# A change to a kernel

A Trainium2 kernel in raw Bass. Each change is traced through the code before it is run; then its result is given, and at the end why.

## The inputs

The reference program's inputs, by name, type and shape:

~~~text
x: float32 [8, 256, 512]
ctx_2048: float32 [8, 256, 512]
mask_Bx1x2048_bf1: bool [8, 1, 512]
L0_xattn_Wq: float32 [256, 256]
L0_xattn_bq: float32 [256]
L0_xattn_Wk: float32 [256, 256]
L0_xattn_bk: float32 [256]
L0_xattn_Wv: float32 [256, 256]
L0_xattn_bv: float32 [256]
L1_xattn_ln1_w: float32 [512]
L1_xattn_ln1_b: float32 [512]
L1_xattn_ln2_w: float32 [512]
L1_xattn_ln2_b: float32 [512]
L1_xattn_maa_x: float32 [512]
L1_xattn_maa_w1: float32 [512, 160]
L1_xattn_maa_w2: float32 [5, 32, 512]
L1_xattn_maa_stack: float32 [1, 5, 512]
L1_xattn_time_decay: float32 [512]
L1_xattn_td_w1: float32 [512, 64]
L1_xattn_td_w2: float32 [64, 512]
L1_xattn_u: float32 [32, 16, 1]
L1_xattn_Wr: float32 [512, 512]
L1_xattn_Wk: float32 [512, 512]
L1_xattn_Wv: float32 [512, 512]
L1_xattn_Wg: float32 [512, 512]
L1_xattn_Wo: float32 [512, 512]
L1_xattn_gn_w: float32 [512]
L1_xattn_gn_b: float32 [512]
L1_xattn_ffn_maa_k: float32 [512]
L1_xattn_ffn_maa_r: float32 [512]
L1_xattn_Wfk: float32 [512, 512]
L1_xattn_Wfr: float32 [512, 512]
L1_xattn_Wfv: float32 [512, 512]
L2_xattn_ln1_scale: float32 [512]
L2_xattn_ln1_offset: float32 [512]
L2_xattn_wq1: float32 [512, 2048]
L2_xattn_bq1: float32 [2048]
L2_xattn_wk1: float32 [512, 2048]
L2_xattn_bk1: float32 [2048]
L2_xattn_wv1: float32 [512, 2048]
L2_xattn_bv1: float32 [2048]
L2_xattn_wo1: float32 [2048, 512]
L2_xattn_bo1: float32 [512]
L2_xattn_bias_k1: float32 [1, 1, 16, 128]
L2_xattn_bias_v1: float32 [1, 1, 16, 128]
L2_xattn_ln2_scale: float32 [512]
L2_xattn_ln2_offset: float32 [512]
L2_xattn_wq2: float32 [512, 2048]
L2_xattn_bq2: float32 [2048]
L2_xattn_wk2: float32 [512, 2048]
L2_xattn_bk2: float32 [2048]
L2_xattn_wv2: float32 [512, 2048]
L2_xattn_bv2: float32 [2048]
L2_xattn_wo2: float32 [2048, 512]
L2_xattn_bo2: float32 [512]
L2_xattn_bias_k2: float32 [1, 1, 16, 128]
L2_xattn_bias_v2: float32 [1, 1, 16, 128]
L2_xattn_ln_mlp_scale: float32 [512]
L2_xattn_ln_mlp_offset: float32 [512]
L2_xattn_w_fc1: float32 [512, 2048]
L2_xattn_b_fc1: float32 [2048]
L2_xattn_w_fc2: float32 [2048, 512]
L2_xattn_b_fc2: float32 [512]
L3_xattn_theta_w: float32 [128, 256]
L3_xattn_theta_b: float32 [128]
L3_xattn_phi_w: float32 [128, 256]
L3_xattn_phi_b: float32 [128]
L3_xattn_g_w: float32 [128, 256]
L3_xattn_g_b: float32 [128]
L3_xattn_w_w: float32 [256, 128]
L3_xattn_w_b: float32 [256]
L3_xattn_bn_gamma: float32 [256]
L3_xattn_bn_beta: float32 [256]
L3_xattn_bn_mean: float32 [256]
L3_xattn_bn_var: float32 [256]
~~~

## The kernel

This version passes the check below. Parts that the changes do not touch are left out, as marked.

~~~python
from contextlib import ExitStack
import concourse.bass as bass
from concourse import mybir
B, L, E = 8, 256, 512
P = 128
EC = E // P
LC = L // P
LN_EPS = 1e-5
H0, D0 = 16, L // 16
G0 = 4
HG = H0 // G0
CG = HG * D0
# ... lines 13 to 24 left out
AHEAD = 128
# ... lines 26 to 28 left out
def layer0(nc, x, xT, ctx, mask_row, mask_col, wqk, qkb, aug, wv, bv, mask_sel, ident_in, x1T):
    with ExitStack() as stack:
        def sb(name, shape, dt=F32):
            return stack.enter_context(nc.sbuf_tensor("a_" + name, shape, dt))
        sems = []
        def sem(name):
            sems.append(nc.alloc_semaphore("a_" + name))
            return sems[-1]
        def dma_sem(name):
            return stack.enter_context(nc.semaphore("a_" + name))
# ... lines 39 to 62 left out
        XQ = sb("xq", [P, EC, L])
# ... lines 64 to 84 left out
        OUT = XQ
# ... lines 86 to 97 left out
        out_free, out_stored, passed, out_ready = sem("out_free"), dma_sem("out_stored"), sem("passed"), sem("out_ready")
# ... lines 99 to 104 left out
        def after(b, g, by=1):
# ... lines 106 to 253 left out
        def _(pe):
# ... lines 255 to 297 left out
            def maxima(b, g, m, bank=BM, waited=0):
# ... lines 299 to 304 left out
                for a in range(2):
                    rows = head_rows(p, a)
# ... lines 307 to 312 left out
            def scores(b, g, n):
# ... lines 314 to 321 left out
                for i, (keys, queries) in enumerate(((KH, QH), (KH, QL), (KL, QH))):
                    for a in range(2):
                        rows = head_rows(p, a)
# ... lines 325 to 430 left out
        def _(act):
            act.wait_ge(memset_done, 1 + AHEAD)
            def queries(b, g):
                it = b * G0 + g
                act.wait_ge(q_ps, it + 1 + AHEAD)
                act.activation(QH[:, g, :], ps[:, BX, :], ACT.Identity, bias=QKB[:, 0, g:g + 1]).then_inc(qh_ready, 1)
            def keys(b, g):
                it = b * G0 + g
                act.wait_ge(k_ps, it + 1 + AHEAD)
                act.activation(KH[:, g, :], ps[:, BX, :], ACT.Identity, bias=QKB[:, 1, g:g + 1]).then_inc(kh_ready, 1)
# ... lines 441 to 445 left out
            def cut_c(b):
                act.activation(CH[:, :, :], C[:, :, :], ACT.Copy).then_inc(xc_high, 1)
# ... lines 448 to 452 left out
            def take_pair(b, g, p):
# ... lines 454 to 456 left out
                act.activation(OT[:, p, :], ps[:, BO, :], ACT.Copy).then_inc(ot_ready, 1)
# ... lines 458 to 516 left out
        def _(dve):
            def mask_rows(b):
                dve.wait_ge(inputs_in, (b + 1) * N_IN + AHEAD)
                dve.wait_ge(k_ps, b * G0 + AHEAD)
                dve.tensor_scalar(MBRR[:, :], M8R[:, :], -NEG, NEG, ALU.mult, ALU.add).then_inc(mask_ready, 1)
# ... lines 522 to 535 left out
            def queries(b, g):
                it = b * G0 + g
                dve.wait_ge(qh_ready, it + 1 + AHEAD)
                dve.scalar_tensor_tensor(QL[:, g, :], ps[:, BX, :], QKB[:, 0, g:g + 1], QH[:, g, :], ALU.add, ALU.subtract).then_inc(ql_ready, 1)
            def keys(b, g):
                it = b * G0 + g
                dve.wait_ge(kh_ready, it + 1 + AHEAD)
                dve.scalar_tensor_tensor(KL[:, g, :], ps[:, BX, :], QKB[:, 1, g:g + 1], KH[:, g, :], ALU.add, ALU.subtract).then_inc(kl_ready, 1)
# ... lines 544 to 566 left out
            def take_values(b, half):
# ... lines 568 to 570 left out
                dve.tensor_tensor(VS[:, 2 * half:2 * half + 2, :], ps[:, BX, :].rearrange("p (c m) -> p c m", c=2),
                                  BVB[:, :].unsqueeze(1).broadcast_to([P, 2, L]), ALU.add).then_inc(vs_ready, 1)
            def mask_x(b):
                dve.wait_ge(stats_x_in, (b + 1) * N_STATS + AHEAD)
                dve.wait_ge(out_ready, b + AHEAD)
# ... lines 576 to 657 left out
(V_LN1W, V_LN1B, V_LN2W, V_LN2B, V_MAAX, V_STACK, V_TD, V_U, V_GNW, V_GNB, V_FK, V_FR) = \
# ... lines 659 to 661 left out
MIX_K, MIX_W, MIX_V, MIX_R, MIX_G = range(5)
MIXES = (MIX_K, MIX_R, MIX_W, MIX_V, MIX_G)
def layer1(nc, x1T, prevs, s0, vecs, w8, maa_w1, maa_w2, td_w1, td_w2, selv, selg, blk, bmc, bb, x2T):
    with ExitStack() as stack:
        def sb(name, shape, dt=F32):
            return stack.enter_context(nc.sbuf_tensor("b_" + name, shape, dt))
        sems = []
        def sem(name):
            sems.append(nc.alloc_semaphore("b_" + name))
            return sems[-1]
        def dma_sem(name):
            return stack.enter_context(nc.semaphore("b_" + name))
        QUADS = EC * 4
        STEPS = EC * S1
# ... lines 676 to 688 left out
        VEC = sb("vec", [P, NV1, EC])
# ... lines 690 to 694 left out
        XB = sb("xb", [P, EC, L])
        XCA = sb("xca", [P, EC, L])
        ZA = sb("za", [P, EC, L])
        XPA = sb("xpa", [P, EC, L + 1])
        SXA = sb("sxa", [P, EC, L])
        SDA = sb("sda", [P, L])
        XF = sb("xf", [P, 2, EC, L])
# ... lines 702 to 707 left out
        VX = sb("vx", [P, 2, 2, EC, L], F32R)
        GT = sb("gt", [P, 2, EC, L])
        OG = sb("og", [P, 2, EC, L])
        SB = sb("sb", [P, 3, 4, L + 1])
        SQB = sb("sqb", [P, EC, L])
        ZB = sb("zb", [P, EC, L])
        XPB = sb("xpb", [P, EC, L + 1])
        SXB = sb("sxb", [P, EC, L])
# ... lines 716 to 722 stand in the diff
        def half(bank, i):
            return ps[:, bank, (i % 2) * L:(i % 2 + 1) * L]
        def both(bank):
            return ps[:, bank, :].rearrange("p (c t) -> p c t", c=2)
        def spread_bank(quad, s):
            return SPREAD + 2 * (quad % 2) + s // 2
        consts_in, w1_in, pv_in, memset_done, sel_ready, bo_ready = [sem(n) for n in ("consts_in", "w1_in", "pv_in", "memset_done", "sel_ready", "bo_ready")]
# ... lines 730 to 749 stand in the diff
        def stages(b):
            return (b if 0 <= b < B else None), (b + 1 if b + 1 < B else None), (b - 1 if b >= 1 else None)
        def at(n, first, count, every=1):
            i, r = divmod(n - first, every)
            return i if r == 0 and 0 <= i < count else None
        def mix_at(n, lag):
            for e, first in enumerate(MIX_AT):
                for i in range(2):
                    if n == first + 2 * i + lag:
                        return e, i
            return None
        @block.sync
        def _(sp):
# ... lines 763 to 774 left out
            for t in range(1, B + 2):
                if t < B:
                    sp.wait_ge(a_xc, t + AHEAD)
                    sp.dma_start(XA[:, :, :], x1T[t]).then_inc(x_in, 16)
                    if t > 1:
                        sp.wait_ge(s_ready, (t - 1) * QUADS + AHEAD)
                        sp.wait_ge(first_in, (t - 1) * QUADS + AHEAD)
                    sp.dma_start(S0[:, t % 2], s0[t]).then_inc(s0_in[t % 2], 16)
                post = t - 2
                if post >= 0:
                    if post > 0:
                        sp.wait_ge(out_ready, post + AHEAD)
                        sp.dma_start(x2T[post - 1], OUT[:, :, :]).then_inc(out_stored, 16)
                    sp.dma_start(XB[:, :, :], x1T[post]).then_inc(res_in, 16)
            sp.wait_ge(out_ready, B + AHEAD)
            sp.dma_start(x2T[B - 1], OUT[:, :, :]).then_inc(out_stored, 16)
            sp.wait_ge(out_stored, B * 16 + AHEAD)
        @block.tensor
        def _(pe):
            pe.wait_ge(memset_done, 1 + AHEAD)
            def spread(b, q):
# ... lines 796 to 802 stand in the diff
                    pe.wait_ge(s_ready, quad - 1 + AHEAD)
                for i in range(2):
                    for a in range(2):
                        mm = pe.matmul(half(spread_bank(quad, 2 * a), i), SELV[:, 2 * jq + i, :], VX[:, b % 2, a, c, :], start=True, stop=True, skip_group_check=True)
                mm.then_inc(spread_ps, 1)
            def gather(b, q):
                quad = b * QUADS + q
# ... lines 810 to 817 left out
            def before_pa(u):
                if u >= 1:
                    pe.wait_ge(pa_read, u + AHEAD)
# ... lines 821 to 825 left out
            def pre_stage(t, n):
                if n == PA_MEAN:
                    pe.wait_ge(x_in, (t + 1) * 16 + AHEAD)
                    if t > 0:
                        pe.wait_ge(mix_read, t * 10 + AHEAD)
# ... lines 831 to 845 left out
                if n == PA_H1:
# ... lines 847 to 849 left out
                    mm.then_inc(h_ps, 1)
                if mix_at(n, 0):
                    e, i = mix_at(n, 0)
                    f = MIXES[e]
                    strip = slice(32 * (f % 4), 32 * (f % 4) + 32)
                    if e == 0 and i == 0:
                        pe.wait_ge(t_ready, t + 1 + AHEAD)
                    else:
                        pe.wait_ge(mix_read, t * 10 + e * 2 + i + AHEAD)
                    for o in range(2 * i, 2 * i + 2):
                        mm = pe.matmul(half(PF, o), W2[strip, f // 4, o * P:(o + 1) * P], T0[strip, :] if f < 4 else T1[:, :], start=True, stop=True,
                                       skip_group_check=True)
                    mm.then_inc(mix_ps, 1)
                for first, unit, e, w in ((AT_K, U_K, 0, W_K), (AT_R, U_R, 1, W_R), (AT_V, U_V, 3, W_V), (AT_G, U_G, 4, W_G)):
                    i = at(n, first, 2, 2)
                    if i is not None:
                        u = t * UNITS + unit + i
                        if i == 0:
                            pe.wait_ge(xf_ready, t * 5 + e + 1 + AHEAD)
# ... lines 869 to 878 stand in the diff
                    pe.wait_ge(xf_ready, t * 5 + 3 + AHEAD)
                    before_pa(u)
                    for k in range(EC):
                        mm = pe.matmul(half(PA, 0)[0:DD, :], TW1[:, k, :], XF[:, 0, k, :], start=(k == 0), stop=(k == EC - 1), skip_group_check=True)
                    mm.then_inc(pa_ps, 1)
                i = at(n, AT_TW2, 2)
                if i is not None:
                    u = t * UNITS + U_TW2 + i
                    before_pa(u)
                    for o in range(2 * i, 2 * i + 2):
                        mm = pe.matmul(half(PA, o), TW2[:, o * P:(o + 1) * P], TW[:, :], start=True, stop=True, skip_group_check=True)
                    mm.then_inc(pa_ps, 1)
                i = at(n, AT_BONUS, 2)
                if i is not None:
                    if i == 0:
                        pe.wait_ge(rk_ready, t + 1 + AHEAD)
# ... lines 895 to 899 left out
                    mm.then_inc(pa_ps, 1)
            def post_stage(s, n):
                i = at(n, AT_GM, 2, 2)
                if i is not None:
                    pe.wait_ge(og_ready, s * EC + 2 * i + 2 + AHEAD)
                    if i == 0:
                        pe.wait_ge(fv_read, s * 2 + AHEAD)
# ... lines 907 to 917 left out
                i = at(n, AT_BB, 2, 2)
                if i is not None:
# ... lines 920 to 923 left out
                    for c in range(2 * i, 2 * i + 2):
                        mm = pe.matmul(half(PB, c), BB[:, c, :], RS[:, :], start=True, stop=True, skip_group_check=True)
                    mm.then_inc(bb_ps, 1)
                i = at(n, AT_WO, 2, 2)
                if i is not None:
                    if i == 0:
                        pe.wait_ge(gated, s + 1 + AHEAD)
                        pe.wait_ge(gs_ready, s * 2 + 2 + AHEAD)
# ... lines 932 to 938 stand in the diff
                    for k in range(EC):
                        mm = pe.matmul(half(PB, 0), MEANW[:, :], XB[:, k, :], start=(k == 0), stop=(k == EC - 1), skip_group_check=True)
                    mm.then_inc(p_mean, 1)
                if n == AT_VAR:
                    pe.wait_ge(p_sq, s + 1 + AHEAD)
                    for k in range(EC):
                        mm = pe.matmul(half(PB, 1), MEANW[:, :], SQB[:, k, :], start=(k == 0), stop=(k == EC - 1), skip_group_check=True)
                    mm.then_inc(p_var, 1)
                i = at(n, AT_FK, 2, 2)
                if i is not None:
                    if i == 0:
                        pe.wait_ge(fk_in, s + 1 + AHEAD)
                        pe.wait_ge(p_sd, s + 1 + AHEAD)
# ... lines 952 to 955 left out
                    project(PB, W_FK, i, XK).then_inc(fk_ps, 1)
                i = at(n, AT_FR, 2, 2)
                if i is not None:
# ... lines 959 to 963 left out
                    else:
                        pe.wait_ge(tr_ready, s * 2 + 1 + AHEAD)
                    project(PB, W_FR, i, XR).then_inc(fr_ps, 1)
                i = at(n, AT_FV, 2, 2)
                if i is not None:
                    if i == 0:
                        pe.wait_ge(tr_ready, (s + 1) * 2 + AHEAD)
                        if s == 0:
                            pe.wait_ge(weights_in[W_FV], 16)
                    else:
                        pe.wait_ge(fv_read, s * 2 + 1 + AHEAD)
                    project(PB, W_FV, i, KK).then_inc(fv_ps, 1)
            for b in range(-1, B + 1):
                scan, pre, post = stages(b)
                for n in range(STEPS):
# ... lines 979 to 983 left out
                    if r == 2:
                        if scan is not None and q > 0:
                            gather(scan, q - 1)
                        if post is not None and q == 0:
                            gather(post, QUADS - 1)
                    if post is not None:
                        post_stage(post, n)
                    if pre is not None:
                        pre_stage(pre, n)
        @block.scalar
        def _(act):
            act.wait_ge(pv_in, 2 * 16 + AHEAD)
            act.wait_ge(memset_done, 1 + AHEAD)
            def pre_stage(t, n):
# ... lines 998 to 1004 stand in the diff
                    act.activation(SDA[:, :], half(PF, 1), ACT.Sqrt, bias=EPS[:, 0:1]).then_inc(a_sd, 1)
                if n == PA_VAR + 5:
                    act.wait_ge(a_xn, t + 1 + AHEAD)
                    if t > 0:
                        act.wait_ge(xf_ready, t * 5 + AHEAD)
                    act.activation(XPA[:, :, 0:1], PV[:, t, :, 1:2], ACT.Copy)
                    for k in range(EC):
                        mm = act.activation(XPA[:, k, 1:L + 1], XCA[:, k, :], ACT.Identity, scale=VEC[:, V_LN1W, k:k + 1], bias=VEC[:, V_LN1B, k:k + 1])
                    act.drain().then_inc(a_xp, 1)
                if n == PA_H1 + 1:
                    act.wait_ge(h_ps, t + 1 + AHEAD)
# ... lines 1016 to 1021 stand in the diff
                        if t >= 2 and i == 0:
                            act.wait_ge(s_ready if unit == U_K else y_ready, (t - 1) * QUADS + AHEAD)
                        act.wait_ge(pa_ps, t * UNITS + unit + i + 1 + AHEAD)
                        act.activation(dst[:, t % 2, 2 * i:2 * i + 2, :], both(PA), ACT.Copy).then_inc(pa_read, 1)
                if n == AT_TW1:
                    act.wait_ge(pa_ps, t * UNITS + U_TW1 + 1 + AHEAD)
                    act.activation(TW[:, :], half(PA, 0)[0:DD, :], ACT.Tanh).then_inc(pa_read, 1)
                i = at(n, AT_TW2, 2)
                if i is not None:
                    if t >= 2 and i == 0:
                        act.wait_ge(s_ready, (t - 1) * QUADS + AHEAD)
                    act.wait_ge(pa_ps, t * UNITS + U_TW2 + i + 1 + AHEAD)
                    for o in range(2 * i, 2 * i + 2):
                        act.activation(WT[:, t % 2, o, :], half(PA, o), ACT.Exp, bias=VEC[:, V_TD, o:o + 1])
                    act.drain().then_inc(pa_read, 1)
                    if i == 1:
                        act.activation(WT[:, t % 2], WT[:, t % 2], ACT.Exp, scale=-1.0).then_inc(w_ready, 1)
                i = at(n, AT_BONUS, 2)
                if i is not None:
                    act.wait_ge(pa_ps, t * UNITS + U_BONUS + i + 1 + AHEAD)
                    act.activation(BON[:, 2 * i:2 * i + 2, :], both(PA), ACT.Copy).then_inc(pa_read, 1)
                i = at(n, AT_V, 2, 2)
                if i is not None:
# ... lines 1045 to 1050 stand in the diff
                    act.drain().then_inc(pa_read, 1)
# ... lines 1052 to 1058 stand in the diff
                    act.activation(GT[:, t % 2, 2 * i:2 * i + 2, :], both(PA), ACT.Copy, scale=0.5)
                    act.activation(TH[:, 2 * i:2 * i + 2, :], both(PA), ACT.Tanh, scale=0.5)
                    act.drain().then_inc(pa_read, 1)
            def post_stage(s, n):
# ... lines 1063 to 1069 stand in the diff
                    if s > 0:
                        act.wait_ge(bb_ps, s * 2 + AHEAD)
                    act.activation(RS[:, :], half(PB, 0)[0:NH1, :], ACT.Sqrt, bias=EPS[0:NH1, 0:1]).then_inc(gd_ready, 1)
                if n == AT_BB + 4:
                    act.wait_ge(gs_ready, s * 2 + 2 + AHEAD)
# ... lines 1075 to 1080 stand in the diff
                    act.activation(SQB[:, :, :], OG[:, s % 2], ACT.Square).then_inc(p_sq, 1)
                if n == AT_VAR + 1:
                    act.wait_ge(p_var, s + 1 + AHEAD)
                    act.activation(SDB[:, :], half(PB, 1), ACT.Sqrt, bias=EPS[:, 0:1]).then_inc(p_sd, 1)
                if n == AT_VAR + 5:
                    act.wait_ge(p_xn, s + 1 + AHEAD)
                    if s > 0:
                        act.wait_ge(fv_ps, s * 2 + AHEAD)
                    act.activation(XPB[:, :, 0:1], PV[:, s, :, 0:1], ACT.Copy)
                    for k in range(EC):
                        act.activation(XPB[:, k, 1:L + 1], OG[:, s % 2, k, :], ACT.Identity, scale=VEC[:, V_LN2W, k:k + 1], bias=VEC[:, V_LN2B, k:k + 1])
                    act.drain().then_inc(p_xp, 1)
                i = at(n, AT_FK, 2, 2)
                if i is not None:
                    if i == 0:
                        act.wait_ge(fr_in, s + 1 + AHEAD)
                    act.wait_ge(fk_ps, s * 2 + i + 1 + AHEAD)
                    act.activation(KK[:, 2 * i:2 * i + 2, :], both(PB), ACT.Relu)
                    act.drain()
                    act.activation(KK[:, 2 * i:2 * i + 2, :], KK[:, 2 * i:2 * i + 2, :], ACT.Square).then_inc(kk_ready, 1)
                i = at(n, AT_FR, 2, 2)
# ... lines 1102 to 1107 stand in the diff
                if q == 0:
                    act.wait_ge(s0_in[b % 2], (b // 2 + 1) * 16 + AHEAD)
                if quad >= 3:
                    act.wait_ge(y_used, quad - 2 + AHEAD)
                act.activation(SB[:, quad % 3, :, 0:1], S0[:, b % 2, c, 4 * jq:4 * jq + 4].unsqueeze(2), ACT.Copy).then_inc(first_in, 1)
            for b in range(-1, B + 1):
                scan, pre, post = stages(b)
                for n in range(STEPS):
# ... lines 1116 to 1118 left out
                    if post is not None:
                        post_stage(post, n)
# ... lines 1121 to 1123 left out
        def _(pool):
            pool.memset(MEANW[:, :], 1.0 / E)
            pool.memset(EPS[:, :], LN_EPS).then_inc(memset_done, 1)
            def pre_stage(t, n):
                if n == PA_VAR + 3:
                    pool.wait_ge(a_rs, t + 1 + AHEAD)
                    pool.tensor_tensor(XCA[:, :, :], XCA[:, :, :], SDA[:, :].unsqueeze(1).broadcast_to([P, EC, L]), ALU.mult).then_inc(a_xn, 1)
# ... lines 1131 to 1151 stand in the diff
                    pool.wait_ge(gt_ready, s + 1 + AHEAD)
# ... lines 1153 to 1165 stand in the diff
                for n in range(STEPS):
                    if post is not None:
                        post_stage(post, n)
                    if pre is not None:
                        pre_stage(pre, n)
                    q, r = divmod(n, 4)
                    if scan is not None and r == 3:
                        quad = scan * QUADS + q
                        pool.wait_ge(s_ready, quad + 1 + AHEAD)
                        pool.wait_ge(first_in, quad + 1 + AHEAD)
                        pool.tensor_tensor(SB[:, quad % 3, :, 0:L], SB[:, quad % 3, :, 0:L],
                                           RT[:, scan % 2, q // 4, :].unsqueeze(1).broadcast_to([P, 4, L]), ALU.mult).then_inc(y_ready, 1)
        @block.vector
        def _(dve):
            dve.wait_ge(pv_in, 2 * 16 + AHEAD)
            def vec(v, o):
                return VEC[:, v, o:o + 1]
# ... lines 1183 to 1188 left out
            def multiply(b, q):
                quad = b * QUADS + q
                c, jq = divmod(q, 4)
                if q == 0:
                    dve.wait_ge(pa_read, b * UNITS + U_K + 2 + AHEAD)
                dve.wait_ge(spread_ps, quad + 1 + AHEAD)
                first = spread_bank(quad, 0)
                a = ps[:, first:first + 2, :].rearrange("p b (s t) -> p (b s) t", s=2)
                dve.tensor_tensor(a, KT[:, b % 2, c, :].unsqueeze(1).broadcast_to([P, 4, L]), a, ALU.mult).then_inc(a_ready, 1)
            def scan_step(b, n):
                q, r = divmod(n, 4)
                quad = b * QUADS + q
                c, jq = divmod(q, 4)
                if n == 0:
                    dve.wait_ge(w_ready, b + 1 + AHEAD)
# ... lines 1204 to 1206 left out
                    if quad >= 3:
                        dve.wait_ge(y_used, quad - 2 + AHEAD)
                mm = dve.tensor_tensor_scan(SB[:, quad % 3, r, 1:L + 1], WT[:, b % 2, c, :], half(spread_bank(quad, r), r), S0[:, b % 2, c, 4 * jq + r:4 * jq + r + 1],
                                            ALU.mult, ALU.add)
                if r == 3:
# ... lines 1212 to 1218 stand in the diff
                    dve.wait_ge(a_mean, t + 1 + AHEAD)
                    if t > 0:
                        dve.wait_ge(gt_ready, t + AHEAD)
                    dve.tensor_tensor(XCA[:, :, :], XA[:, :, :], half(PF, 0).unsqueeze(1).broadcast_to([P, EC, L]), ALU.subtract).then_inc(a_xc, 1)
                if n == PA_VAR + 2:
                    dve.wait_ge(a_sd, t + 1 + AHEAD)
                    dve.reciprocal(SDA[:, :], SDA[:, :]).then_inc(a_rs, 1)
                if n == PA_H0 - 1:
                    dve.wait_ge(a_sx, t + 1 + AHEAD)
                    dve.wait_ge(a_var, t + 1 + AHEAD)
# ... lines 1229 to 1255 stand in the diff
                    dve.wait_ge(gm_ps, s * 2 + i + 1 + AHEAD)
                    dve.tensor_tensor(OG[:, s % 2, 2 * i:2 * i + 2, :], OG[:, s % 2, 2 * i:2 * i + 2, :],
                                      both(PB), ALU.subtract).then_inc(gc_ready, 1)
                if n == AT_GV + 3:
                    dve.wait_ge(gd_ready, s + 1 + AHEAD)
                    dve.reciprocal(RS[:, :], RS[:, :]).then_inc(gr_ready, 1)
                i = at(n, AT_BB + 1, 2, 2)
                if i is not None:
                    dve.wait_ge(bb_ps, s * 2 + i + 1 + AHEAD)
# ... lines 1265 to 1276 stand in the diff
                    dve.tensor_tensor(OG[:, s % 2], XB[:, :, :], half(PB, 0).unsqueeze(1).broadcast_to([P, EC, L]), ALU.subtract).then_inc(p_xc, 1)
                if n == AT_VAR + 2:
                    dve.wait_ge(p_sd, s + 1 + AHEAD)
                    dve.reciprocal(SDB[:, :], SDB[:, :]).then_inc(p_rs, 1)
                for first, dst, v, done in ((AT_FK - 2, XK, V_FK, fk_in), (AT_FK - 1, XR, V_FR, fr_in)):
                    if n == first:
                        dve.wait_ge(p_sx, s + 1 + AHEAD)
                        dve.wait_ge(wo_ps, (s + 1) * 2 + AHEAD)
                        dve.wait_ge(p_var, s + 1 + AHEAD)
# ... lines 1286 to 1302 stand in the diff
                    q, r = divmod(n, 4)
                    if scan is not None:
                        if n == 0:
                            multiply(scan, 0)
                        if r == 3 and q + 1 < QUADS:
                            multiply(scan, q + 1)
                        scan_step(scan, n)
                    if post is not None and n == 3:
                        take_sums(post, EC - 1)
                    if scan is not None and n > 4 and n % 16 == 3:
# ... lines 1313 to 1322 stand in the diff
W2 = EC * P
HSTEP = 4
PARTS = 12
(V2_NW, V2_NB, V2_BO) = range(3)
(C2_BQ, C2_BK, C2_KEY, C2_BV) = range(4)
def layer2(nc, x2T, ctxT, wq, wk, wv, heads, value_rows, part_mask, chunk_mask, downs, fc1, fc1_b, vec2, ident_in, x3T):
    with ExitStack() as stack:
        def sb(name, shape, dt=F32):
            return stack.enter_context(nc.sbuf_tensor("c_" + name, shape, dt))
        sems = []
        def sem(name):
            sems.append(nc.alloc_semaphore("c_" + name))
            return sems[-1]
        def dma_sem(name):
            return stack.enter_context(nc.semaphore("c_" + name))
# ... lines 1338 to 1346 left out
        VEC = sb("vec", [P, 3, 3, EC])
# ... lines 1348 to 1365 left out
        PB = sb("pb", [P, 3, 4])
# ... lines 1367 to 1386 left out
        S = {n: sem(n) for n in names.split()}
# ... lines 1388 to 1392 left out
        piece_in = [sem(f"piece_in{i}") for i in range(5)]
        piece_high = [sem(f"piece_high{i}") for i in range(5)]
        piece_cut = [sem(f"piece_cut{i}") for i in range(5)]
        rows_in = [sem(f"rows_in{i}") for i in range(2)]
# ... lines 1397 to 1425 left out
        def _(sp):
# ... lines 1427 to 1442 left out
            def pair(b, more):
# ... lines 1444 to 1477 left out
        def _(pool):
# ... lines 1479 to 1482 left out
            def cut(slot, count):
                pool.wait_ge(piece_high[slot], count + 1 + AHEAD)
                pool.sem_inc(passed, 1)
                pool.tensor_tensor(piece(WL, slot), piece(WR, slot), piece(WH, slot), ALU.subtract).then_inc(piece_cut[slot], 1)
            def norm_low(n):
                for k in range(EC):
                    pool.wait_ge(h_high, n * EC + k + 1 + AHEAD)
                    pool.sem_inc(passed, 1)
                    pool.tensor_tensor(HL[:, k, :], H[:, k, :], HH[:, k, :], ALU.subtract).then_inc(h_ready, 1)
# ... lines 1492 to 1521 left out
        def _(pe):
# ... lines 1523 to 1554 left out
            def values(b, a, j, half):
                pe.wait_ge(v_low, v_count(b, a, j) * 2 + half + AHEAD)
# ... lines 1557 to 1574 left out
            def turn(N):
# ... lines 1576 to 1584 left out
                pe.transpose(ps[0:PARTS, BS, 384:384 + P], PB[:, :, :].rearrange("p a i -> p (a i)"), ID[:, :]).then_inc(tb_ps, 1)
# ... lines 1586 to 1602 left out
            with pe.Fori(0, NPAIR) as b:
                with pe.Fori(0, 2) as a:
# ... lines 1605 to 1614 left out
                    def head(j, c, first=False):
                        u, v = c % 2, c // 2
                        N = (b * 2 + a) * H2 + j * 2 + u
# ... lines 1618 to 1662 left out
        def _(act):
            act.wait_ge(memset_done, 1 + AHEAD)
            def norm(n, middle=None):
# ... lines 1666 to 1671 left out
                act.activation(SD[:, :], ps[:, BK, :], ACT.Sqrt, bias=EPS[:, 0:1]).then_inc(sd_ready, 1)
                for k in range(EC):
                    act.wait_ge(h_full, n * EC + k + 1 + AHEAD)
                    act.activation(HH[:, k, :], H[:, k, :], ACT.Copy).then_inc(h_high, 1)
            def cut(slot, count):
                act.wait_ge(piece_in[slot], (count + 1) * 16 + AHEAD)
                act.activation(piece(WH, slot), piece(WR, slot), ACT.Copy).then_inc(piece_high[slot], 1)
            def queries(N, u):
                act.wait_ge(col_ready, N + 1 + AHEAD)
                act.wait_ge(q_ps, N + 1 + AHEAD)
                act.activation(QH[:, u, :], ps[:, BQ, :], ACT.Identity, bias=COL[:, u, C2_BQ:C2_BQ + 1]).then_inc(q_high, 1)
# ... lines 1683 to 1695 left out
            with act.Fori(0, NPAIR) as b:
                act.wait_ge(ct_in, (b + 1) * 32 + AHEAD)
                act.activation(CTH[:, :, :], CT, ACT.Copy).then_inc(ct_high, 1)
                with act.Fori(0, 2) as a:
# ... lines 1700 to 1712 left out
                    def head(j, c, first=False):
                        u, v = c % 2, c // 2
                        N = (b * 2 + a) * H2 + j * 2 + u
# ... lines 1716 to 1721 left out
                        if not first:
                            context(N - 1, 1 - u)
                            act.activation(G[:, j * 2 + u - 1, :], ps[:, BC, :], ACT.Identity, bias=COL[:, 1 - u, C2_BV:C2_BV + 1]).then_inc(c_ready, 1)
# ... lines 1725 to 1734 left out
                        for i in range(2):
                            act.wait_ge(t_ps, N * 2 + i + 1 + AHEAD)
                            act.wait_ge(c_ps, N + AHEAD)
                            act.activation(PTH[:, i, :, :], ps[:, BT + i, :].rearrange("p (t q) -> p t q", t=2), ACT.Copy).then_inc(pt_high, 1)
# ... lines 1739 to 1753 left out
                    def context_high(j, u):
                        act.wait_ge(g_used, b * 48 + a * 16 + j * 4 + u - 1 + AHEAD)
                        act.sem_inc(passed, 1)
                        act.activation(GH[:, u % 2, :], G[:, j * 4 + u, :], ACT.Copy).then_inc(g_high, 1)
                    head_steps(act, head)
                    context(N0 + H2 - 1, 1)
                    act.activation(G[:, H2 - 1, :], ps[:, BC, :], ACT.Identity, bias=COL[:, 1, C2_BV:C2_BV + 1]).then_inc(c_ready, 1)
# ... lines 1761 to 1768 left out
                with act.Fori(0, FC2 // 2) as f:
                    for u in range(2):
# ... lines 1771 to 1774 left out
                        act.activation(G[:, EC + u, :], ps[:, BQ + u, :], ACT.Gelu, bias=FB[:, f * 2 + u, :]).then_inc(gelu_ready, 1)
        @block.vector
        def _(dve):
            dve.wait_ge(consts_in, 6 * 16 + AHEAD)
            dve.wait_ge(memset_done, 1 + AHEAD)
            def norm(n, v, middle=None):
                dve.wait_ge(mean_ps, n + 1 + AHEAD)
                for k in range(EC):
                    dve.tensor_tensor(H[:, k, :], X[:, k, :], ps[:, BQ, :], ALU.subtract).then_inc(xc_ready, 1)
# ... lines 1784 to 1788 left out
                for k in range(EC):
                    dve.tensor_tensor(H[:, k, :], H[:, k, :], SD[:, :], ALU.mult)
                    dve.drain()
                    dve.tensor_scalar(H[:, k, :], H[:, k, :], VEC[:, v, V2_NW, k:k + 1], VEC[:, v, V2_NB, k:k + 1], ALU.mult, ALU.add).then_inc(h_full, 1)
# ... lines 1793 to 1799 left out
            def rows(N, count, u):
# ... lines 1801 to 1822 left out
            with dve.Fori(0, NPAIR) as b:
# ... lines 1824 to 1827 left out
                with dve.Fori(0, 2) as a:
# ... lines 1829 to 1834 left out
                    def head(j, c, first=False):
                        u, v = c % 2, c // 2
                        N = (b * 2 + a) * H2 + j * 2 + u
# ... lines 1838 to 1912 left out
def layer3(nc, x3T, ctx, theta_w, pg_w, pg_b, w_w, vec3, ident_in, out):
    with ExitStack() as stack:
        def sb(name, shape, dt=F32):
            return stack.enter_context(nc.sbuf_tensor("d_" + name, shape, dt))
        sems = []
        def sem(name):
            sems.append(stack.enter_context(nc.semaphore("d_" + name)))
            return sems[-1]
# ... lines 1921 to 1924 left out
        VEC = sb("vec", [P, NV3])
# ... lines 1926 to 1933 left out
        TH = sb("th", [P, E])
# ... lines 1935 to 1940 left out
        out_stored = stack.enter_context(nc.semaphore("d_out_stored"))
# ... lines 1942 to 2079 left out
def _l2(I):
# ... lines 2081 to 2085 left out
    rows=np.concatenate([np.stack([g('bias_v'+i).reshape(16,128),g('bv'+i).reshape(16,128)],1) for i in '12'])
# ... lines 2087 to 2120 left out
    I = {k: np.asarray(v) for k, v in inputs.items()}
# ... lines 2122 to 2131 left out
~~~

## The check

Each version is built for the chip and then run in the instruction-level simulator with its race detector on. The run must end, and the outputs must be finite and agree with the reference within bounds. A version can fail by a data race, a semaphore race, a deadlock, NaN or inf, wrong values, a read of memory that it has not written, or a refusal by the build. The simulator fills memory that was never written with NaN and refuses most reads of bytes that still belong to an earlier tile. The race detector takes semaphore waits and drains, with what follows from them, as order. Queue order serves between TensorE's matmuls and transposes, except in the row-tile case below; on another engine it does not order a compute instruction's write after an earlier compute instruction's read, whatever the distance. It also counts as data races, when nothing orders them, two engines on one PSUM bank and 32-partition quadrant, reads included; two matmuls from different row tiles of one tiling mode into one bank and quadrant; and two Pool instructions in which different Q7 cores both read or both write the same 16 partitions, the cores being counted from each operand's start partition. A wait on an engine's compute instruction covers its earlier compute instructions. Most reads of SBUF or PSUM bytes last written under another tensor's name are refused, padding included.

## Change 1, to the kernel above

~~~diff
--- before.py
+++ after.py
@@ -716,7 +716,7 @@
         SDB = sb("sdb", [P, L])
         RS = sb("rs", [NH1, L])
         SQA, TH, BON = ZA, XCA, XCA
-        XK, XR, KK, TR, OUT = ZB, SQB, XPB[:, :, 0:L], SXB, ZB
+        XK, XR, KK, TR, FV, OUT = ZB, SQB, XPB[:, :, 0:L], SXB, SQB, ZB
         SELF = ZB[:, :, :].rearrange("p a (b m) -> p (a b) m", m=P)
         ps = stack.enter_context(nc.psum_tensor("b_ps", [P, 8, 512], F32))
         SPREAD, GATHER, PF, PA, PB = 0, 4, 5, 6, 7
@@ -730,20 +730,20 @@
         weights_in = [dma_sem(f"weights_in{w}") for w in range(8)]
         x_in, s0_in, res_in = sem("x_in"), [sem(f"s0_in{i}") for i in range(2)], sem("res_in")
         a_mean, a_xc, a_sq, a_var, a_sd, a_rs, a_xn, a_xp, a_sx, a_z = [sem("a_" + n) for n in ("mean", "xc", "sq", "var", "sd", "rs", "xn", "xp", "sx", "z")]
-        h_ps, t_ready, mix_ps, mix_read, xf_ready = [sem(n) for n in ("h_ps", "t_ready", "mix_ps", "mix_read", "xf_ready")]
-        pa_ps, pa_read, v_read, rk_ready, w_ready, gt_ready = [sem(n) for n in ("pa_ps", "pa_read", "v_read", "rk_ready", "w_ready", "gt_ready")]
+        h_ps, t_ready, mix_ps, mix_read, xm_ready, xf_ready = [sem(n) for n in ("h_ps", "t_ready", "mix_ps", "mix_read", "xm_ready", "xf_ready")]
+        pa_ps, pa_read, v_low, v_bonus, rk_ready, w_ready, gt_ready = [sem(n) for n in ("pa_ps", "pa_read", "v_low", "v_bonus", "rk_ready", "w_ready", "gt_ready")]
         spread_ps, first_in, a_ready, s_ready, y_ready, y_used, og_ready = [sem(n) for n in ("spread_ps", "first_in", "a_ready", "s_ready", "y_ready", "y_used", "og_ready")]
         gm_ps, gc_ready, gq_ready, gv_ps, gd_ready, gr_ready, bb_ps, gs_ready, gn_ready, gated = \
             [sem(n) for n in ("gm_ps", "gc_ready", "gq_ready", "gv_ps", "gd_ready", "gr_ready", "bb_ps", "gs_ready", "gn_ready", "gated")]
-        wo_ps, x1_ready, p_mean, p_xc, p_sq, p_var, p_sd, p_rs, p_xn, p_xp, p_sx = \
-            [sem(n) for n in ("wo_ps", "x1_ready", "p_mean", "p_xc", "p_sq", "p_var", "p_sd", "p_rs", "p_xn", "p_xp", "p_sx")]
+        wo_ps, wo_read, x1_ready, p_mean, p_xc, p_sq, p_var, p_sd, p_rs, p_xn, p_xp, p_sx = \
+            [sem(n) for n in ("wo_ps", "wo_read", "x1_ready", "p_mean", "p_xc", "p_sq", "p_var", "p_sd", "p_rs", "p_xn", "p_xp", "p_sx")]
         fk_in, fr_in, fk_ps, kk_ready, fr_ps, tr_ready, fv_ps, fv_read, out_ready, out_stored = \
             [sem(n) for n in ("fk_in", "fr_in", "fk_ps", "kk_ready", "fr_ps", "tr_ready", "fv_ps", "fv_read", "out_ready", "out_stored")]
         U_K, U_R, U_TW1, U_TW2, U_BONUS, U_V, U_G, UNITS = 0, 2, 4, 5, 7, 9, 11, 13
         PA_MEAN, PA_VAR, PA_H0, PA_H1 = 1, 5, 16, 17
         MIX_AT = (19, 25, 30, 37, 44)
-        AT_K, AT_R, AT_TW1, AT_TW2, AT_BONUS, AT_V, AT_G = 26, 33, 38, 40, 43, 47, 55
-        AT_GM, AT_GV, AT_BB, AT_WO, AT_MEAN, AT_VAR, AT_FK, AT_FR, AT_FV = 4, 10, 14, 22, 28, 32, 43, 51, 59
+        AT_K, AT_R, AT_TW1, AT_TW2, AT_BONUS, AT_V, AT_G = 27, 33, 38, 40, 43, 47, 55
+        AT_GM, AT_GV, AT_BB, AT_WO, AT_MEAN, AT_VAR, AT_FK, AT_FR, AT_FV = 4, 10, 14, 22, 29, 33, 44, 51, 59
         stack.callback(nc.all_engine_barrier)
         stack.callback(lambda: nc.clear_and_free_semaphores(sems))
         block = stack.enter_context(nc.Block())
@@ -796,7 +796,7 @@
                 quad = b * QUADS + q
                 c, jq = divmod(q, 4)
                 if q == 0:
-                    pe.wait_ge(v_read, (b + 1) * 2 + AHEAD)
+                    pe.wait_ge(v_low, (b + 1) * 2 + AHEAD)
                     if b == 0:
                         pe.wait_ge(sel_ready, 1 + AHEAD)
                 if quad >= 2:
@@ -869,10 +869,6 @@
                             if t == 0:
                                 pe.wait_ge(weights_in[w], 16)
                         before_pa(u)
-                        if unit == U_G and i == 0:
-                            pe.wait_ge(v_read, (t + 1) * 2 + AHEAD)
-                        if unit == U_V and i == 1:
-                            pe.wait_ge(v_read, t * 2 + 1 + AHEAD)
                         project(PA, w, i, XF[:, e % 2]).then_inc(pa_ps, 1)
                 if n == AT_TW1:
                     u = t * UNITS + U_TW1
@@ -932,7 +928,7 @@
                         if s == 0:
                             pe.wait_ge(weights_in[W_O], 16)
                     else:
-                        pe.wait_ge(x1_ready, s * 2 + 1 + AHEAD)
+                        pe.wait_ge(wo_read, s * 2 + 1 + AHEAD)
                     project(PB, W_O, i, ZB).then_inc(wo_ps, 1)
                 if n == AT_MEAN:
                     pe.wait_ge(x1_ready, (s + 1) * 2 + AHEAD)
@@ -998,7 +994,7 @@
                 if n == PA_MEAN + 2:
                     act.wait_ge(a_xc, t + 1 + AHEAD)
                     if t > 0:
-                        act.wait_ge(pa_ps, (t - 1) * UNITS + U_BONUS + 2 + AHEAD)
+                        act.wait_ge(v_low, t * 2 + AHEAD)
                     act.activation(SQA[:, :, :], XCA[:, :, :], ACT.Square).then_inc(a_sq, 1)
                 if n == PA_VAR + 1:
                     act.wait_ge(a_var, t + 1 + AHEAD)
@@ -1016,6 +1012,14 @@
                     act.activation(T0[:, :], half(PF, 0), ACT.Tanh)
                     act.activation(T1[:, :], half(PF, 1)[0:DM, :], ACT.Tanh)
                     act.drain().then_inc(t_ready, 1)
+                if mix_at(n, 1):
+                    e, i = mix_at(n, 1)
+                    if i == 0 and (t > 0 or e >= 2):
+                        act.wait_ge(pa_ps, t * UNITS + (U_K, U_K, U_K + 2, U_R + 2, U_TW1 + 1)[e] + AHEAD)
+                    act.wait_ge(mix_ps, t * 10 + e * 2 + i + 1 + AHEAD)
+                    for o in range(2 * i, 2 * i + 2):
+                        act.activation(XF[:, e % 2, o, :], half(PF, o), ACT.Identity, bias=VEC[:, V_STACK + MIXES[e], o:o + 1])
+                    act.drain().then_inc(mix_read, 1)
                 for first, unit, dst in ((AT_K, U_K, KT), (AT_R, U_R, RT)):
                     i = at(n, first, 2, 2)
                     if i is not None:
@@ -1045,6 +1049,7 @@
                     if t >= 2 and i == 0:
                         act.wait_ge(spread_ps, (t - 1) * QUADS + AHEAD)
                     act.wait_ge(pa_ps, t * UNITS + U_V + i + 1 + AHEAD)
+                    act.activation(ZA[:, 2 * i:2 * i + 2, :], both(PA), ACT.Copy)
                     for a in range(2):
                         rows = slice(64 * a, 64 * a + 64)
                         act.activation(VX[rows, t % 2, a, 2 * i:2 * i + 2, :], both(PA)[rows], ACT.Copy)
@@ -1052,7 +1057,7 @@
                 i = at(n, AT_G, 2, 2)
                 if i is not None:
                     if i == 0:
-                        act.wait_ge(v_read, (t + 1) * 2 + AHEAD)
+                        act.wait_ge(v_bonus, (t + 1) * 2 + AHEAD)
                         if t >= 2:
                             act.wait_ge(gated, t - 1 + AHEAD)
                     act.wait_ge(pa_ps, t * UNITS + U_G + i + 1 + AHEAD)
@@ -1063,7 +1068,7 @@
                 if n == AT_GM + 4:
                     act.wait_ge(gc_ready, s * 2 + 2 + AHEAD)
                     if s > 0:
-                        act.wait_ge(fr_ps, s * 2 + AHEAD)
+                        act.wait_ge(out_ready, s + AHEAD)
                     act.activation(SQB[:, :, :], OG[:, s % 2], ACT.Square).then_inc(gq_ready, 1)
                 if n == AT_GV + 1:
                     act.wait_ge(gv_ps, s + 1 + AHEAD)
@@ -1075,6 +1080,12 @@
                     for c in range(EC):
                         act.activation(OG[:, s % 2, c, :], OG[:, s % 2, c, :], ACT.Identity, scale=VEC[:, V_GNW, c:c + 1], bias=VEC[:, V_GNB, c:c + 1])
                     act.drain().then_inc(gn_ready, 1)
+                i = at(n, AT_WO + 1, 2, 2)
+                if i is not None:
+                    if s > 0 and i == 0:
+                        act.wait_ge(out_ready, s + AHEAD)
+                    act.wait_ge(wo_ps, s * 2 + i + 1 + AHEAD)
+                    act.activation(SXB[:, 2 * i:2 * i + 2, :], both(PB), ACT.Copy).then_inc(wo_read, 1)
                 if n == AT_MEAN + 2:
                     act.wait_ge(p_xc, s + 1 + AHEAD)
                     act.wait_ge(gv_ps, s + 1 + AHEAD)
@@ -1102,6 +1113,10 @@
                 if i is not None:
                     act.wait_ge(fr_ps, s * 2 + i + 1 + AHEAD)
                     act.activation(TR[:, 2 * i:2 * i + 2, :], both(PB), ACT.Tanh, scale=0.5).then_inc(tr_ready, 1)
+                i = at(n, AT_FV + 1, 2, 2)
+                if i is not None:
+                    act.wait_ge(fv_ps, s * 2 + i + 1 + AHEAD)
+                    act.activation(FV[:, 2 * i:2 * i + 2, :], both(PB), ACT.Copy).then_inc(fv_read, 1)
             def states(b, q):
                 quad = b * QUADS + q
                 c, jq = divmod(q, 4)
@@ -1131,21 +1146,23 @@
                 if n == PA_VAR + 7:
                     pool.wait_ge(a_xp, t + 1 + AHEAD)
                     if t > 0:
-                        pool.wait_ge(mix_read, t * 10 + AHEAD)
+                        pool.wait_ge(xm_ready, t * 5 + AHEAD)
                     pool.tensor_tensor(SXA[:, :, :], XPA[:, :, 0:L], XPA[:, :, 1:L + 1], ALU.subtract).then_inc(a_sx, 1)
-                if mix_at(n, 2) and mix_at(n, 2)[1] == 1:
-                    e = mix_at(n, 2)[0]
-                    pool.wait_ge(mix_read, t * 10 + e * 2 + 2 + AHEAD)
+                if mix_at(n, 4) and mix_at(n, 4)[1] == 1:
+                    e = mix_at(n, 4)[0]
+                    pool.wait_ge(xm_ready, t * 5 + e + 1 + AHEAD)
                     pool.tensor_tensor(XF[:, e % 2], XF[:, e % 2], XPA[:, :, 1:L + 1], ALU.add).then_inc(xf_ready, 1)
                 if n == AT_R + 4:
                     pool.wait_ge(pa_read, t * UNITS + U_R + 2 + AHEAD)
                     pool.wait_ge(h_ps, t + 1 + AHEAD)
                     pool.tensor_tensor(ZA[:, :, :], RT[:, t % 2], KT[:, t % 2], ALU.mult).then_inc(rk_ready, 1)
-                if n == AT_G + 5:
-                    pool.wait_ge(pa_read, t * UNITS + U_G + 2 + AHEAD)
-                    pool.tensor_scalar(TH[:, :, :], TH[:, :, :], 1.0, None, ALU.add)
-                    pool.drain()
-                    pool.tensor_tensor(GT[:, t % 2], TH[:, :, :], GT[:, t % 2], ALU.mult).then_inc(gt_ready, 1)
+                i = at(n, AT_V + 2, 2, 2)
+                if i is not None:
+                    pair = slice(2 * i, 2 * i + 2)
+                    if t >= 2 and i == 0:
+                        pool.wait_ge(p_xp, t - 1 + AHEAD)
+                    pool.wait_ge(pa_read, t * UNITS + U_V + i + 1 + AHEAD)
+                    pool.tensor_tensor(OG[:, t % 2, pair, :], ZA[:, pair, :], BON[:, pair, :], ALU.mult).then_inc(v_bonus, 1)
             def post_stage(s, n):
                 if n == AT_BB + 6:
                     pool.wait_ge(gn_ready, s + 1 + AHEAD)
@@ -1153,13 +1170,19 @@
                     if s > 0:
                         pool.wait_ge(out_stored, s * 16 + AHEAD)
                     pool.tensor_tensor(ZB[:, :, :], OG[:, s % 2], GT[:, s % 2], ALU.mult).then_inc(gated, 1)
+                i = at(n, AT_WO + 3, 2, 2)
+                if i is not None:
+                    pair = slice(2 * i, 2 * i + 2)
+                    if i == 0:
+                        pool.wait_ge(res_in, (s + 1) * 16 + AHEAD)
+                    pool.wait_ge(wo_read, s * 2 + i + 1 + AHEAD)
+                    pool.tensor_tensor(XB[:, pair, :], XB[:, pair, :], SXB[:, pair, :], ALU.add).then_inc(x1_ready, 1)
                 if n == AT_VAR + 3:
                     pool.wait_ge(p_rs, s + 1 + AHEAD)
                     pool.tensor_tensor(OG[:, s % 2], OG[:, s % 2], SDB[:, :].unsqueeze(1).broadcast_to([P, EC, L]), ALU.mult).then_inc(p_xn, 1)
                 if n == AT_VAR + 7:
                     pool.wait_ge(p_xp, s + 1 + AHEAD)
-                    if s > 0:
-                        pool.wait_ge(fv_read, s * 2 + AHEAD)
+                    pool.wait_ge(x1_ready, (s + 1) * 2 + AHEAD)
                     pool.tensor_tensor(SXB[:, :, :], XPB[:, :, 0:L], XPB[:, :, 1:L + 1], ALU.subtract).then_inc(p_sx, 1)
             for b in range(-1, B + 1):
                 scan, pre, post = stages(b)
@@ -1212,7 +1235,7 @@
                     mm.then_inc(s_ready, 1)
             def take_sums(b, c):
                 dve.wait_ge(y_used, b * QUADS + 4 * c + 4 + AHEAD)
-                dve.wait_ge(v_read, b * 2 + c // 2 + 1 + AHEAD)
+                dve.wait_ge(v_bonus, b * 2 + c // 2 + 1 + AHEAD)
                 dve.tensor_tensor(OG[:, b % 2, c, :], OG[:, b % 2, c, :], half(GATHER, c), ALU.add).then_inc(og_ready, 1)
             def pre_stage(t, n):
                 if n == PA_MEAN + 1:
@@ -1229,27 +1252,23 @@
                     for o in range(EC):
                         dve.scalar_tensor_tensor(ZA[:, o, :], SXA[:, o, :], vec(V_MAAX, o), XPA[:, o, 1:L + 1], ALU.mult, ALU.add)
                     dve.drain().then_inc(a_z, 1)
-                if mix_at(n, 1):
-                    e, i = mix_at(n, 1)
-                    if i == 0:
-                        if t > 0 or e >= 2:
-                            dve.wait_ge(pa_ps, (t * UNITS + (U_K, U_K, U_K + 2, U_R + 2, U_TW1 + 1)[e]) + AHEAD)
-                    dve.wait_ge(mix_ps, t * 10 + e * 2 + i + 1 + AHEAD)
-                    for o in range(2 * i, 2 * i + 2):
-                        mm = dve.scalar_tensor_tensor(XF[:, e % 2, o, :], half(PF, o), vec(V_STACK + MIXES[e], o), SXA[:, o, :], ALU.add, ALU.mult)
-                    dve.drain().then_inc(mix_read, 1)
-                i = at(n, AT_V + 1, 2, 2)
+                if mix_at(n, 3) and mix_at(n, 3)[1] == 1:
+                    e = mix_at(n, 3)[0]
+                    dve.wait_ge(mix_read, t * 10 + e * 2 + 2 + AHEAD)
+                    dve.tensor_tensor(XF[:, e % 2], XF[:, e % 2], SXA[:, :, :], ALU.mult).then_inc(xm_ready, 1)
+                i = at(n, AT_V + 3, 2, 2)
                 if i is not None:
                     pair = slice(2 * i, 2 * i + 2)
                     if t >= 2 and i == 0:
-                        dve.wait_ge(p_xp, t - 1 + AHEAD)
                         dve.wait_ge(spread_ps, (t - 1) * QUADS + AHEAD)
                     dve.wait_ge(pa_read, t * UNITS + U_V + i + 1 + AHEAD)
                     for a in range(2):
                         rows, other = slice(64 * a, 64 * a + 64), slice(64 - 64 * a, 128 - 64 * a)
-                        dve.tensor_tensor(VX[other, t % 2, a, pair, :], both(PA)[rows], VX[rows, t % 2, a, pair, :], ALU.subtract)
-                    dve.tensor_tensor(OG[:, t % 2, pair, :], both(PA), BON[:, pair, :], ALU.mult)
-                    dve.drain().then_inc(v_read, 1)
+                        dve.tensor_tensor(VX[other, t % 2, a, pair, :], ZA[rows, pair, :], VX[rows, t % 2, a, pair, :], ALU.subtract)
+                    dve.drain().then_inc(v_low, 1)
+                if n == AT_G + 7:
+                    dve.wait_ge(pa_read, t * UNITS + U_G + 2 + AHEAD)
+                    dve.scalar_tensor_tensor(GT[:, t % 2], TH[:, :, :], 1.0, GT[:, t % 2], ALU.add, ALU.mult).then_inc(gt_ready, 1)
             def post_stage(s, n):
                 i = at(n, AT_GM + 1, 2, 2)
                 if i is not None:
@@ -1265,12 +1284,6 @@
                     dve.wait_ge(gq_ready, s + 1 + AHEAD)
                     dve.tensor_tensor(OG[:, s % 2, 2 * i:2 * i + 2, :], OG[:, s % 2, 2 * i:2 * i + 2, :],
                                       both(PB), ALU.mult).then_inc(gs_ready, 1)
-                i = at(n, AT_WO + 1, 2, 2)
-                if i is not None:
-                    if i == 0:
-                        dve.wait_ge(res_in, (s + 1) * 16 + AHEAD)
-                    dve.wait_ge(wo_ps, s * 2 + i + 1 + AHEAD)
-                    dve.tensor_tensor(XB[:, 2 * i:2 * i + 2, :], XB[:, 2 * i:2 * i + 2, :], both(PB), ALU.add).then_inc(x1_ready, 1)
                 if n == AT_MEAN + 1:
                     dve.wait_ge(p_mean, s + 1 + AHEAD)
                     dve.wait_ge(gated, s + 1 + AHEAD)
@@ -1286,17 +1299,14 @@
                         for o in range(EC):
                             dve.scalar_tensor_tensor(dst[:, o, :], SXB[:, o, :], vec(v, o), XPB[:, o, 1:L + 1], ALU.mult, ALU.add)
                         dve.drain().then_inc(done, 1)
-                i = at(n, AT_FV + 1, 2, 2)
-                if i is not None:
-                    pair = slice(2 * i, 2 * i + 2)
-                    dve.wait_ge(fv_ps, s * 2 + i + 1 + AHEAD)
-                    if i == 0:
-                        dve.wait_ge(tr_ready, (s + 1) * 2 + AHEAD)
-                        dve.wait_ge(fk_ps, (s + 1) * 2 + AHEAD)
-                    dve.scalar_tensor_tensor(OUT[:, pair, :], TR[:, pair, :], 1.0, both(PB), ALU.add, ALU.mult).then_inc(fv_read, 1)
-                if n == STEPS - 1:
-                    dve.wait_ge(fv_read, (s + 1) * 2 + AHEAD)
-                    dve.scalar_tensor_tensor(OUT[:, :, :], OUT[:, :, :], 0.5, XB[:, :, :], ALU.mult, ALU.add).then_inc(out_ready, 1)
+            def finish(s):
+                dve.wait_ge(fv_read, (s + 1) * 2 + AHEAD)
+                dve.wait_ge(tr_ready, (s + 1) * 2 + AHEAD)
+                dve.wait_ge(fk_ps, (s + 1) * 2 + AHEAD)
+                dve.wait_ge(x1_ready, (s + 1) * 2 + AHEAD)
+                dve.scalar_tensor_tensor(OUT[:, :, :], TR[:, :, :], 1.0, FV[:, :, :], ALU.add, ALU.mult)
+                dve.drain()
+                dve.scalar_tensor_tensor(OUT[:, :, :], OUT[:, :, :], 0.5, XB[:, :, :], ALU.mult, ALU.add).then_inc(out_ready, 1)
             for b in range(-1, B + 1):
                 scan, pre, post = stages(b)
                 for n in range(STEPS):
@@ -1313,10 +1323,13 @@
                         take_sums(scan, n // 16 - 1)
                     if b == -1 and n == PA_VAR:
                         constants()
+                    if post is not None and post > 0 and n == 3:
+                        finish(post - 1)
                     if post is not None:
                         post_stage(post, n)
                     if pre is not None:
                         pre_stage(pre, n)
+            finish(B - 1)
 H2, K2, F2 = 16, 128, 2048
 N2 = 2 * L
 FC2 = F2 // P
~~~

### Trace

1. Hunks in order.
- Alias `FV` = `SQB`.
- New semaphores `xm_ready`, `v_low`, `v_bonus`, `wo_read`; `v_read` goes; `AT_K` 27, `AT_MEAN` 29, `AT_VAR` 33, `AT_FK` 44.
- PE: `spread` waits `v_low`; two `v_read` waits on bank PA removed; the W_O projection i=1 waits `wo_read`.
- ACT: the `SQA` square waits `v_low`; new PF→`XF` evacuation (`mix_read`); new PA→`ZA` copy; `TH` write waits `v_bonus`; `SQB` square waits `out_ready`; new PB→`SXB` (`wo_read`); new PB→`FV` (`fv_read`).
- Pool: `SXA` and the `XF` add wait `xm_ready`; gate block replaced by `OG = ZA*BON` (`v_bonus`); new `XB += SXB` (`x1_ready`); `SXB` write waits `x1_ready`.
- DVE: `take_sums` waits `v_bonus`; `XF *= SXA` (`xm_ready`); `VX` low part reads `ZA` (`v_low`); gate moved here; `finish(s)` is moved to n=3 of the next pass, and after the loop.

2. Schedule. `QUADS` = 16 and `divmod(n, 4)` give n = 0..63. Pass b has pre = b+1, post = b-1. Mix, lag 1: ACT at n = 20,22 / 26,28 / 31,33 / 38,40 / 45,47. Lag 3, i=1: DVE at 24, 30, 35, 42, 49. Lag 4: Pool at 25, 31, 36, 43, 50. PE consumers K 27, R 33, TW1 38, V 47, G 55 all come after their producers. DVE's gate at `AT_G + 7` = 62 and the FV copies at 60, 62 fall inside 64 steps, so the counts 10, 5, 5 and 2 per trip are reached.

3. Slot `XF[:, e % 2]` reuse. For e=2, ACT at n=31 waits `pa_ps` t·13+2, the K projections at PE n=27, 29. For e=3, n=38 waits t·13+4 (R at 33, 35). For e=4, n=45 waits t·13+5 (TW1 at 38). For e=0 it waits t·13, the previous G projection. Each PE reader had waited `xf_ready`, so the DVE and Pool accesses are covered too. Can the ACT waits hang? PE's K i=1 at 29 needs `pa_read` t·13+1 from ACT n=27, which precedes ACT n=31. PE mix e=2 at n=30 needs `mix_read` t·10+4 from ACT n=28. No cycle. Bank PF is now read only by ACT in this phase, and PE's `mix_read` wait orders it.

4. `ZA` copy at n=47, 49. The previous reader is the bonus matmul (units 7, 8); `act.wait_ge(pa_ps, t*UNITS + U_V + i + 1)` = t·13+10 covers them. Readers are Pool at 49, 51 and DVE at 50, 52, both behind `pa_read` t·13+10+i. PA has only ACT as reader now, so `before_pa` replaces the removed waits. The DVE subtract has `ZA[rows]` and `VX[rows]` starting in the same quadrant.

5. Next write of `ZA`: the `SQA` square at n=3 of trip t waits `v_low` 2t, which covers only DVE's reads. What covers Pool's read? ACT at n=55 of trip t-1 executed `act.wait_ge(v_bonus, (t + 1) * 2)` earlier in its stream; that wait closes it. `TH` aliases `BON`, and the same wait protects Pool's read of `BON`. `BON` was written under `pa_read` 8, 9, below the value Pool waits for.

6. `OG = ZA*BON` on Pool waits `p_xp` t-1, for post s = t-2 in the same pass. ACT increments it at `AT_VAR + 5` = 38, before 49. DVE's `XCA` write still waits `gt_ready`, now its own increment at n=62, which orders it after the `TH` read.

7. `SXB` copy, post s, n=23. It waits `out_ready` s, given by `finish(s-1)` at DVE n=3 of this pass, the last reader of `TR` = `SXB`. Pool's `XB` add at 25, 27 waits `wo_read` and `res_in`. Pool's later `SXB` write waits `x1_ready` 2(s+1), its own earlier reads. PE's mean at 29 waits `x1_ready`, which follows `wo_read` 2s+2, so PB is free. The reload of `XB` follows `sp.wait_ge(out_ready, post)`.

8. SP ordering. For iteration t, post = t-2. `XB` load for post needs `out_ready` post = `finish(post-1)`, in pass b = post+1 = t-1, n=3. Earlier in the iteration SP waits `a_xc` t (pass t-2) and `s_ready` (t-1)·16 (end of pass t-2). The next iteration waits `a_xc` t+1, at DVE n=2 of pass t-1, and `s_ready` t·16, at the end of pass t-1; the store and load for post were issued before these. Pool's `ZB` write at n=20 of pass post+1 waits `out_stored` post·16, from the store issued just after `finish(post-1)`. No cycle. Last trip: pass 8 has post 7 and `finish(6)`; `finish(7)` after the loop brings `out_ready` to 8.

9. `FV` = `SQB` = `XR`. ACT writes `FV` at 60, 62 after `fv_ps`; the FR matmuls that read `XR` precede the FV matmuls on PE, so that wait covers them. The next write of `SQB`, at n=8 of the next pass, waits `out_ready` s, which follows both the `FV` read and (via `tr_ready`) `fr_ps`. `OUT` = `ZB` = `XK` is guarded by `fk_ps` in `finish`. PE's GM at n=4 waits `fv_read` 2s, now from ACT.

10. Can `finish` at n=3 stall DVE in a cycle? It needs ACT n=62 of the previous pass. That needs PE's FV i=1 at 61, which needs `fv_read` from ACT n=60. All of these lie in the earlier pass. `take_sums(post, 3)` at n=3 needs `v_bonus` 2·post+2, given two passes earlier.

11. Shifted post times. `XK` at 42, `XR` at 43, Pool `SXB` at 40, FK on PE at 44, 46, ACT kk at 44, 46 (waits `fr_in` from DVE 43), FR at 51. Producers precede consumers. ACT handles post before pre at each n; at n=44 PE does FK, then mix e=4 i=0, which needs `mix_read` t·10+8 from ACT n=40. The FK and FR wait lines 952–963 are left out.

12. `SXA` write of trip t waits `xm_ready` 5t, the last DVE reader. The PE mean waits `mix_read` 10t for PF. ACT's `XPA` write waits `xf_ready` 5t. `GT[:, t % 2]` is written by DVE at 62 after `pa_read` t·13+13; Pool reads it behind `gt_ready`. The `WT` exp at n=41 and the mix at 40 touch separate tiles.

13. Values. (PF+stack)·SXA + XPA, (TH+1)·GT and (TR+1)·FV·0.5+XB match the old forms. `ZA` is fp32, so the low part of V is unchanged. No SBUF is added; three more semaphores net. Pool operands are all SBUF and start at partition 0. `SELF` = `ZB` is read by `constants()` in pass -1, long before `finish(0)`.

14. Weighing. No hang, unordered access or illegal operand was found in the printed lines. The riskiest new access is the `SQA` write over `ZA` after Pool's read, closed by `act.wait_ge(v_bonus, (t + 1) * 2 + AHEAD)`. The residual risk lies in the omitted FK/FR waits. The forecast is a pass.

Verdict before the run: it passes the check (chance of passing: 80 in 100).

### Result

The version passed the check. It also gave the right result on a Trainium2 chip.

## Why change 1 passed

A near version failed with a data race:

~~~text
RaceCondition: Serialization hazard (Pool instruction with Q7 core 0 reading SBUF partitions 64-79 then Pool instruction with Q7 core 4 reading SBUF partitions 64-79): the earlier instruction is Pool instruction #250 and engine Pool is only synchronized with Pool instructions through #248 when the current instruction issues; two Q7 cores both reading, or both writing, the same 16 SBUF partitions at the same time can corrupt data and hang the Pool engine (seen on trn2 hardware). Make the Pool engine wait for the earlier instruction's completion before it issues the current one.
Earlier instruction:
[cut]
~~~

From that version to this one (the hunks that bear on the fault; 5 others are left out):

~~~diff
--- before.py
+++ after.py
@@ -1162,11 +1162,6 @@
                     if t >= 2 and i == 0:
                         pool.wait_ge(p_xp, t - 1 + AHEAD)
-                        pool.wait_ge(spread_ps, (t - 1) * QUADS + AHEAD)
                     pool.wait_ge(pa_read, t * UNITS + U_V + i + 1 + AHEAD)
-                    for a in range(2):
-                        rows, other = slice(64 * a, 64 * a + 64), slice(64 - 64 * a, 128 - 64 * a)
-                        pool.tensor_tensor(VX[other, t % 2, a, pair, :], ZA[rows, pair, :], VX[rows, t % 2, a, pair, :], ALU.subtract)
-                    pool.tensor_tensor(OG[:, t % 2, pair, :], ZA[:, pair, :], BON[:, pair, :], ALU.mult)
-                    pool.drain().then_inc(v_read, 1)
+                    pool.tensor_tensor(OG[:, t % 2, pair, :], ZA[:, pair, :], BON[:, pair, :], ALU.mult).then_inc(v_bonus, 1)
             def post_stage(s, n):
                 if n == AT_BB + 6:
@@ -1262,4 +1257,14 @@
                     dve.wait_ge(mix_read, t * 10 + e * 2 + 2 + AHEAD)
                     dve.tensor_tensor(XF[:, e % 2], XF[:, e % 2], SXA[:, :, :], ALU.mult).then_inc(xm_ready, 1)
+                i = at(n, AT_V + 3, 2, 2)
+                if i is not None:
+                    pair = slice(2 * i, 2 * i + 2)
+                    if t >= 2 and i == 0:
+                        dve.wait_ge(spread_ps, (t - 1) * QUADS + AHEAD)
+                    dve.wait_ge(pa_read, t * UNITS + U_V + i + 1 + AHEAD)
+                    for a in range(2):
+                        rows, other = slice(64 * a, 64 * a + 64), slice(64 - 64 * a, 128 - 64 * a)
+                        dve.tensor_tensor(VX[other, t % 2, a, pair, :], ZA[rows, pair, :], VX[rows, t % 2, a, pair, :], ALU.subtract)
+                    dve.drain().then_inc(v_low, 1)
                 if n == AT_G + 7:
                     dve.wait_ge(pa_read, t * UNITS + U_G + 2 + AHEAD)
~~~

The fragile place is the V block: two subtracts with `rows, other = slice(64 * a, 64 * a + 64), slice(64 - 64 * a, 128 - 64 * a)` and the full-width multiply `OG = ZA * BON`.

The near version issued all three on Pool with no wait between them. The check's rule and the message decide the case: Q7 cores are counted from each operand's start partition, and two cores may not both read or both write the same 16 partitions unordered. For a = 1, `ZA[rows, pair, :]` starts at partition 64, so core 0 reads 64-79. The multiply starts at 0, so core 4 reads 64-79. Likely #250 is that subtract and the current instruction the multiply; the message is cut.

This version keeps the subtracts on VectorE, `dve.tensor_tensor(VX[other, ...], ZA[rows, pair, :], VX[rows, ...], ALU.subtract)`. The multiply stays on Pool, where every printed operand starts at partition 0, so each partition group keeps one core.

Harm from the near version on a chip: not run.

The trace in hindsight. Step 13 decided it with "Pool operands are all SBUF and start at partition 0", but gave it one clause and did not tie it to the core rule. Step 14 ranked the `SQA` write over `ZA` as riskiest; the near version failed at Pool's partition-shifted operands instead.

Some steps rested on left-out lines. Step 2 inferred 64 steps without `S1`. Step 11 assumed ACT runs post before pre, and left the FK and FR waits open. Step 13 guessed that `constants()` reads `SELF`. The pass settles the FK and FR doubt for the simulator's race detector.

To carry over. When elementwise work is moved onto Pool, list the start partition of every operand. Unordered Pool instructions whose operands start at different partitions and overlap can put different Q7 cores on the same 16 partitions, and when both read or both write them the check reports that as a race, even for two reads.
